# A change to a kernel

A Trainium2 kernel in raw Bass for eight cores. Each change is traced through the code before it is run; then its result is given, and at the end why.

## The inputs

The reference program's inputs, by name, type and shape, before any split over the cores:

~~~text
L0_attn_x: float32 [8, 2048, 2048]
L0_attn_Wi: float32 [128, 2048]
L0_attn_Wo: float32 [2048, 128]
L0_attn_A_log: float32 [128, 16]
L0_attn_Wb: float32 [16, 128]
L0_attn_Wc: float32 [16, 128]
L0_attn_Wdt: float32 [128, 128]
L0_attn_b_dt: float32 [128]
L0_attn_Wg: float32 [128, 2048]
L0_ffn_w_norm: float32 [2048]
L0_ffn_w_gv: float32 [16384, 2048]
L0_ffn_w_out: float32 [2048, 8192]
~~~

## The kernel

This version passes the check below. Parts that the changes do not touch are left out, as marked.

~~~python
import contextlib
import itertools
import numpy as np
import concourse.bass as bass
import concourse.mybir as mybir
from concourse.bass_utils import run_bass_kernel_spmd
F32 = mybir.dt.float32
BF16 = mybir.dt.bfloat16
FP8 = mybir.dt.float8e4
FP16 = mybir.dt.float16
ALU = mybir.AluOpType
AF = mybir.ActivationFunctionType
AX = mybir.AxisListType
S = 2048
D = 2048
NSC = 128
KST = 16
H = 8192
TS = 512
NTS = S // TS
DC = D // 128
HC = H // 128
NT = S // 128
# ... lines 24 to 30 stand in the diff
NU = 2
NQS = 10
NW = 3
NSET = 2 * HC
GATE, VAL = 1, 0
PB, PD, PC, PA = range(4)
CH = (("P1", PA, "A11", "B11", True), ("P7", PD, "S3", "T3", True),
      ("P2", PB, "A12", "B21", True), ("P6", PA, "S2", "T2", False),
      ("P4", PD, "A22", "T4", False), ("P3", PC, "S4", "B22", True),
      ("P5", PA, "S1", "T1", False))
OX = (("P1", PA, "A11", "B11"), ("P7", PD, "S3", "T3"), ("P2", PB, "A12", "B21"),
      ("P4", PD, "A22", "T4"), ("P6", PA, "S2", "T2"), ("P3", PC, "S4", "B22"),
      ("P5", PA, "S1", "T1"))
FOLD = ((PA, 0, 0), (PD, 3, 1), (PB, 0, 2), (PD, 2, 3), (PA, 2, 4), (PC, 1, 5), (PA, 1, 6),
        (PA, 3, 6))
FOLD_PREV = {2: 0, 4: 3, 6: 5, 7: 1}
FOLD_END = (2, 4, 6, 7)
UOP = ("A11", "A21", "S3", "A12", "A22", "S1", "S2", "S4")
URUN = {"A11": 0, "S3": 1, "A12": 2, "A22": 3, "S2": 4, "S4": 5, "S1": 6}
WROW = {"B11": 0, "B22": 1, "B21": 2, "B12": 3, "T1": 4, "T2": 5, "T4": 6, "T3": 7}
NRUN = 32
NPAIR = 16
NUS = 11
AOP = {"A11": 0, "A12": 1, "A22": 2, "S1": 3, "S2": 4, "S3": 5, "S4": 6}
SUM, SSQ, MU, MU2, VAR, SD, RS, V1, V2, SD2, RI, GM, HM, RH, SR, SUMB = range(16)
def n_sign(jp, h, i):
    p = (0, 2, 1, 3)[i] if jp == 0 else i
    return 4 * (2 * jp + (h == VAL)) + p + 1
def n_wsum(jp, h, name):
    return 4 * (2 * jp + (h == VAL)) + {"S3": 1, "S1": 2, "S2": 3, "S4": 4}[name]
def n_prod(n, name):
    order = ("P1", "P2", "P7", "P6", "P4", "P3", "P5") if n == 0 else tuple(c[0] for c in CH)
    return 7 * n + order.index(name) + 1
def n_snap(n, name):
    return 4 * n + ("p1", "p7", "u2", "u4").index(name) + 1
def n_gate(n, v):
    return 2 * (n // 2) + v + 1
def front_loads():
    seq = [("wi",), ("wg",)] + [("xq", 0, c) for c in range(4)] + [("wo",)]
    g = [0]
    def act(n=1):
        for _ in range(n):
            if g[0] < 2 * HC - 2:
                seq.append(("act", g[0]))
                g[0] += 1
    def dve(keep=False):
        if g[0] < 2 * HC - (0 if keep else 2):
            seq.append(("keep" if keep else "dve", g[0]))
            g[0] += 1
    act(2)
    for t in range(NSTEP + 22):
        q, k = divmod(t, KST)
        if t < NSTEP and q + 1 < NTS and k in (1, 3, 5, 7):
            seq.append(("xq", q + 1, (k - 1) // 2))
        act(2 if t < NSTEP and t % 4 == 3 else 1)
        if t >= NSTEP + 8:
            dve()
    for _ in range(NTS):
        dve()
        act()
    while g[0] < 2 * HC - 2:
        act()
        dve()
    dve(True)
    dve(True)
    return seq
ABS_SETS = 44
def out_jobs(n):
    if n == ABS_SETS - 2:
        return 2 * HC - 6 * (ABS_SETS // 2 - 1)
    if n % 2:
        return 1 if n < ABS_SETS - 2 or n in (61, 77, 93, 109, 117) else 0
    if n >= NSET - 2:
        return 0
    return 5 if n < ABS_SETS else 3
WPASS = [int(c) for c in "00101010101010010101010101010111"]
def wpair(M):
    p = WPASS[M]
    return p, WPASS[:M].count(p)
def has_base(i):
# ... lines 111 to 134 left out
    return plan
UNIT_RUNS = [0, 0, 0, 3, 3, 3, 2, 3, 3, 2, 3, 3, 2, 3, 2]
def unit_range(r):
    a = sum(UNIT_RUNS[:r])
    return range(a, a + (UNIT_RUNS[r] if r < len(UNIT_RUNS) else 0))
def opair(G):
    return G if G < 8 else (G - 9) % 8
def n_om(r, x):
    return 7 * r + x + 1
def n_cb(r, k):
    return 8 * r + k + 1
def ulist(m):
    G, l = divmod(m, 8)
    return 2 * opair(G) + (l // 2) % 2, 4 * (G // 8) + 2 * (l // 4) + l % 2
def ustage(m):
    return m if m < 5 else (m - 5) % 3
def uturn(m):
    return 1 if m < 5 else (m - 5) // 3 + 1 + (ustage(m) < 3)
def n_ra(m):
    return m // 2 + 1
def n_rd(m):
    return (m + 1) // 2
def wslot(dp, x):
    return (0, 1, 2, 4, 5, 6, 3)[x] if dp == 0 else 7 + x
def half_loads():
    seq, o = [], 0
    for n in range(NSET):
        jp, s = divmod(n, 4)
        if n == 0:
            seq += [("gv", 0, VAL, i) for i in (0, 2, 1, 3)]
        if s in (1, 3) and jp + 1 < HC // 2:
            seq += [("gv", jp + 1, GATE if s == 1 else VAL, i) for i in range(4)]
        for i in range(out_jobs(n)):
            seq.append(("out", o))
            o += 1
    return seq
G_TILES = [(j, h) for j in range(2, HC) for h in (1, 0)] + [(0, 0), (1, 0), (0, 1), (1, 1)]
def build_program():
    nc = bass.Bass("TRN2", target_bir_lowering=False)
    st = contextlib.ExitStack()
    def din(name, shape):
        return nc.dram_tensor(name, shape, F32, kind="ExternalInput").ap()
    xq = din("xq", [NTS, 4, 128, 4 * TS])
    xn = din("xn", [NT, 128, D])
    wiT = din("wiT", [128, DC * NSC])
    wgT = din("wgT", [128, DC * NSC])
    wdtT = din("wdtT", [NSC, NSC])
    wbT = din("wbT", [NSC, KST])
    wcT = din("wcT", [NSC, KST])
    woT = din("woT", [NSC, D])
    alog = din("alog", [NSC, KST])
    bdt = din("bdt", [NSC, 1])
    wnrep = din("wnrep", [1, D])
    wgvt = din("wgvt", [HC, 2, 128, DC * 128])
    woutT = din("woutT", [HC, 128, D])
    out = nc.dram_tensor("out", [NT, 128, D], F32, kind="ExternalOutput").ap()
    u_sp = nc.dram_tensor("u_sp", [NT, HC // 2, 128, 256], F32, kind="Internal").ap()
    y_sp = nc.dram_tensor("y_sp", [NSC, S], F32, kind="Internal").ap()
    wo_sp = nc.dram_tensor("wo_sp", [NSC, D], BF16, kind="Internal").ap()
    qo_sp = nc.dram_tensor("qo_sp", [2, 8, 2, 128, 16, 256], BF16, kind="Internal").ap()
    r_sp = nc.dram_tensor("r_sp", [8, 2, 128, 4 * TS], F32, kind="Internal").ap()
    def sb(stack, name, shape, dt, side="left"):
        return stack.enter_context(nc.sbuf_tensor(name, shape, dt, side=side))
    def ps(stack, name, shape, dt=F32):
        return stack.enter_context(nc.psum_tensor(name, shape, dt))
    onesf = sb(st, "onesf", [128, 128], F32)
    identf = sb(st, "identf", [128, 128], F32)
    identb = sb(st, "identb", [128, 128], BF16)
    magn = sb(st, "magn", [128, 1], F32)
    magp = sb(st, "magp", [128, 1], F32)
    epsc = sb(st, "epsc", [128, 1], F32)
    nega = sb(st, "nega", [NSC, KST], F32)
    bdt_s = sb(st, "bdt_s", [NSC, 1], F32)
    accg = sb(st, "accg", [128, 2 * HC], F32)
    acco = sb(st, "acco", [128, 2 * HC], F32)
    red2 = sb(st, "red2", [128, 2], F32)
    wsc = sb(st, "wsc", [128, 8], F32)
    st1 = sb(st, "st1", [128, 16 * NT], F32)
    hcl = sb(st, "hcl", [128, NT], F32)
    c1c = sb(st, "c1c", [128, NT], F32)
# ... lines 215 to 223 stand in the diff
    wi_s = sb(sB, "wi_s", [128, DC * NSC], BF16, "right")
    wg_s = sb(sB, "wg_s", [128, DC * NSC], BF16, "right")
    wdt_s = sb(sB, "wdt_s", [NSC, NSC], BF16, "right")
    wdt_f = sb(sB, "wdt_f", [NSC, NSC], F32, "right")
    wbc_f = sb(sB, "wbc_f", [NSC, 2 * KST], F32, "right")
    wbc_b = sb(sB, "wbc_b", [NSC, 2 * KST], BF16, "right")
    alog_s = sb(sB, "alog_s", [NSC, KST], F32, "right")
    carry = sb(sB, "carry", [NSC, KST], F32, "right")
    zbf = sb(sB, "zbf", [NSC, 2 * TS], BF16, "right")
    gsil = sb(sB, "gsil", [NSC, 2 * TS], F32, "right")
    dt_s = sb(sB, "dt_s", [NSC, 2 * TS], F32, "right")
    w_s = sb(sB, "w_s", [NSC, 2 * TS], F32, "right")
    sp2 = sb(sB, "sp2", [NSC, TS], F32, "right")
    ak = sb(sB, "ak", [NSC, 3 * TS], F32, "right")
    uk = sb(sB, "uk", [NSC, 2 * TS], F32, "right")
    stk = sb(sB, "stk", [NSC, 2 * TS], F32, "right")
    pk = sb(sB, "pk", [NSC, 2 * TS], F32, "right")
    yf = sb(sB, "yf", [NSC, TS], F32, "right")
# ... lines 242 to 248 stand in the diff
    c1b = sb(sQ, "c1b", [128, S], F32, "right")
    sA.close()
    Tb = sb(sQ, "Tb", [128, 3 * 8 * TS], FP16, "right")
    sA = contextlib.ExitStack()
    dg = sb(sA, "dg", [128, 2 * TS], F32)
    sA.close()
    sR.close()
    sF = contextlib.ExitStack()
    wop = sb(sF, "wop", [128, NW * 7 * 1024], FP8)
    wa21 = sb(sF, "wa21", [128, 1024], FP8)
    sn = sb(sF, "sn", [128, 4 * TS], F32)
    sg = sb(sF, "sg", [128, 4 * TS], F32)
    Mx = sb(sF, "Mx", [128, S], F32)
    ub = sb(sF, "ub", [128, NU * 2 * TS], F32)
    qs = sb(sF, "qs", [128, NQS * 1024], FP8)
    sF.close()
    s2 = contextlib.ExitStack()
    lt1 = sb(s2, "lt1", [128, 4 * TS], F32)
    wqF = sb(s2, "wqF", [128, 6 * 16 * TS], FP8)
    lt0 = sb(s2, "lt0", [128, 4 * TS], F32)
    s2.close()
    sQ.close()
    pA = contextlib.ExitStack()
    pz = ps(pA, "pz", [NSC, TS])
    pg = ps(pA, "pg", [NSC, TS])
    pb = ps(pA, "pb", [NSC, TS])
    pc = ps(pA, "pc", [NSC, TS])
    py = ps(pA, "py", [NSC, TS])
    pwo = ps(pA, "pwo", [128, 2 * TS])
    ptr = ps(pA, "ptr", [128, D // 2], BF16)
    pA.close()
    pF = contextlib.ExitStack()
    pvg = ps(pF, "pvg", [128, 8 * TS])
    pF.close()
    def sem(name):
        return st.enter_context(nc.semaphore(name))
    s_small, s_wn, s_ysp, s_y0 = sem("small"), sem("wn"), sem("ysp"), sem("y0")
    s_const, s_vconst, s_wdt, s_nega0, s_nega = (sem(n) for n in (
        "const", "vconst", "wdt", "nega0", "nega"))
    rfull = [sem(f"rfull{i}") for i in range(RING)]
    rfree = [sem(f"rfree{i}") for i in range(RING)]
    xfull = [sem(f"xfull{i}") for i in range(NX)]
    s_zg, s_zb, s_gs, s_dtm, s_ln, s_dt, s_w = (sem(n) for n in (
        "zg", "zb", "gs", "dtm", "ln", "dt", "w"))
    s_ak, s_uk, s_st, s_p, s_pb, s_pc, s_yacc, s_cy = (sem(n) for n in (
        "ak", "uk", "st", "p", "pb", "pc", "yacc", "cy"))
    s_yf, s_ybf, s_pwo, s_add, s_sq, s_var, s_v2, s_rt, s_rnd, s_qb, s_ptr, s_q1 = (
        sem(n) for n in ("yf", "ybf", "pwo", "add", "sq", "var", "v2", "rt", "rnd", "qb", "ptr",
                         "q1"))
    s_T, s_dg, s_cm, s_c1, s_red, s_tot, s_mean = (sem(n) for n in (
        "T", "dg", "cm", "c1", "red", "tot", "mean"))
    s_act, s_dve, s_pool = sem("act"), sem("dve"), sem("pool")
    hfull = [sem(f"hfull{i}") for i in range(NHALF)]
    s_ts, s_tsd, s_sign, s_wsum, s_oabs, s_qo, s_so = (sem(n) for n in (
        "ts", "tsd", "sign", "wsum", "oabs", "qo", "so"))
    ufree = [sem(f"us{i}") for i in range(NU)]
    ofree = [sem(f"os{i}") for i in range(NQS)]
    s_tw, s_wnp, s_wnc = sem("tw"), sem("wnp"), sem("wnc")
    s_pr, s_sn, s_x, s_yc, s_g, s_silu, s_u, s_ua, s_mx0, s_mx = (sem(n) for n in (
        "pr", "sn", "x", "yc", "g", "silu", "u", "ua", "mx0", "mx"))
    s_ored, s_otot, s_ord = sem("ored"), sem("otot"), sem("ord")
    wfull = [sem(f"wf{i}") for i in range(14)]
    ust = [sem(f"ust{i}") for i in range(5)]
    ltin = [sem(f"lnt{i}") for i in range(2)]
    rin = [sem(f"rin{i}") for i in range(3)]
    rout = [sem(f"rout{i}") for i in range(2)]
    outd = [sem(f"out{i}") for i in range(3)]
    uin = [sem(f"uin{i}") for i in range(2)]
    uout = [sem(f"uout{i}") for i in range(2)]
    s_y0b, s_wo2, s_om, s_cb, s_yl, s_mu, s_q2d, s_us, s_tu, s_sq2, s_xl, s_last = (sem(n) for n in (
        "y0b", "wo2", "om", "cb", "yl", "mu", "q2d", "us", "tu", "sq2", "xl", "last"))
# ... lines 320 to 326 stand in the diff
    R0 = -(len(FL) - 2) % RING
    def rslot(m):
        return (R0 + m) % RING
    def rturn(m):
        return (m - (rslot(m) - R0) % RING) // RING + 1
    HL = half_loads()
    HM_ = {what: m for m, what in enumerate(HL)}
    def hslot(m):
        return (4 + m) % NHALF
    def hturn(m):
        return (m - (hslot(m) - 4) % NHALF) // NHALF + 1
    def hap(m):
        return ring[:, hslot(m) * 1024:(hslot(m) + 1) * 1024]
    def col(kind, i, n=1):
        return st1[:, kind * NT + i:kind * NT + i + n]
    def half(buf, q):
        return buf[:, (q % 2) * TS:(q % 2 + 1) * TS]
    def akb(t):
        return ak[:, (t % 3) * TS:(t % 3 + 1) * TS]
    def rs(i):
        return res[:, (i % NX) * D:(i % NX + 1) * D]
    def qbi(i):
        return qb[:, (i % 2) * D:(i % 2 + 1) * D]
    xbf = q1[:].bitcast(BF16)
    def xb(q, c):
        return xbf[:, (q * DC + 4 * c) * TS:(q * DC + 4 * c + 4) * TS]
    T_OF = (Ta, Tb)
    def bop(p, name):
        B = lambda kh, q: q1[:, ((2 * p + q) * DC + 8 * kh) * TS:
                             ((2 * p + q) * DC + 8 * kh + 8) * TS]
        if name[0] == "T" and name != "T4":
            i = int(name[1]) - 1
            return T_OF[p][:, i * 8 * TS:(i + 1) * 8 * TS]
        return {"B11": B(0, 0), "B12": B(0, 1), "T4": B(0, 1), "B21": B(1, 0),
                "B22": B(1, 1)}[name]
    def n_T(p, name):
        return 4 * p + {"T3": 1, "T1": 2, "T2": 3, "T4": 4}[name]
    def aop(jp, h, name):
        c = ((2 * jp + (h == VAL)) % NW * 7 + AOP[name]) * 1024
        return wop[:, c:c + 1024]
    def wsrc(jp, h, i):
        return wgvt[2 * jp + i // 2, h][:, (i % 2) * 1024:(i % 2 + 1) * 1024]
    def osrc(i):
        return woutT[i // 2][:, (i % 2) * 1024:(i % 2 + 1) * 1024]
    def tsrc(i):
        (p, c), k = wpair(i // 4), i % 4
        h = k in (1, 3)
        return woutT[32 * p + c + (16 if k in (1, 2) else 0)][:, h * 1024:(h + 1) * 1024]
    def qsl(i):
        return qs[:, (i % NQS) * 1024:(i % NQS + 1) * 1024]
    def n_wfree(jp, h):
        if h == GATE:
            return n_prod(4 * (jp - 2) + 3, "P5") if jp >= 2 else 0
        return n_prod(4 * (jp - 1) + 2, "P5") if jp >= 1 else 0
    def bank(h, b):
        c = ((0 if h == GATE else 4) + b) * TS
        return pvg[:, c:c + TS]
    def bank2(h, b):
        c = ((0 if h == GATE else 4) + b) * TS
        return pvg[:, c:c + 2 * TS]
    def snap_of(i):
        return sn[:, i * TS:(i + 1) * TS]
    def two(buf, v):
        return buf[:, 2 * v * TS:(2 * v + 2) * TS]
    def ubm(m):
        return ub[:, (m % NU) * 2 * TS:(m % NU + 1) * 2 * TS]
    def four(ap):
        return ap.rearrange("p (j t w) -> p j t w", j=2, t=4)
    def quarter(n, v):
        return 2 * ((n // 2) % 2) + v
    s2b = c1b
    yr, wo2 = ring[:, 3072:4096].bitcast(BF16), ring[:, 4096:5120].bitcast(BF16)
    lt2 = ring[:, 3072:5120]
    ta32 = Ta[:, 0:4 * D].bitcast(F32)
    dg2 = ta32[:, D:2 * D]
    wst = Ta[:, 6144:8192].bitcast(FP8)
    q18 = q1[:].bitcast(FP8)
    uslots = [Ta[:, 8192:10240], Ta[:, 10240:12288], Tb[:, 8192:10240], Tb[:, 10240:12288],
              Tb[:, 4096:6144], Tb[:, 6144:8192], Tb[:, 0:2048], Tb[:, 2048:4096],
              Ta[:, 0:2048], Ta[:, 4096:6144], Ta[:, 2048:4096]]
    def uop(G, name):
        return uslots[(8 * G + UOP.index(name)) % NUS]
    def wop2(i):
        o, i = (q18, i) if i < 8 else (wqF, i - 8)
        return o[:, i * 8192:(i + 1) * 8192]
    def stc(m):
        k = ustage(m)
        return ring[:, k * 1024:(k + 1) * 1024] if k < 3 else q1[
            :, 12288 + (k - 3) * 2048:12288 + (k - 2) * 2048].bitcast(F32)
    def lts(r):
        return ((lt0[:], lt1[:])[r % 2] if r < 16 else (lt0[:], lt1[:], lt2)[(r - 16) % 3])
    def ltb(r, b):
        return lts(r)[:, b * TS:(b + 1) * TS]
    def obank(r, b):
        return bank(GATE if r % 2 == 0 else VAL, b)
    def rbank(k, b):
        return bank(GATE, ((PB, PD), (PB, PC))[k][b])
    def unit_bank(t):
        return wst[:, (t % 2) * 2048:(t % 2 + 1) * 2048]
    def n_us(G, name):
        return 4 * G + {"S3": 1, "S1": 2, "S2": 3, "S4": 4}[name]
    def round_wait(e, m):
        e.wait_ge(s_q2, n_ra(m))
        if m >= 1:
            e.wait_ge(s_q2d, n_rd(m))
    def slot_wait(e, G, k):
        idx = 8 * G + k
        if idx >= NUS:
            g, name = (idx - NUS) // 8, UOP[(idx - NUS) % 8]
            if name == "A21":
                e.wait_ge(s_us, 4 * g + 2)
            else:
                e.wait_ge(s_om, n_om(2 * g + 1, URUN[name]))
        elif idx < 2:
            e.wait_ge(s_pr, n_prod(NSET - 3, "P5"))
        elif idx < 8:
            e.wait_ge(s_pr, n_prod(NSET - 1, ("P7", "P6", "P5")[idx // 2 - 1]))
        elif idx == 9:
            e.wait_ge(s_rows, 4)
        else:
            e.wait_ge(s_yr, 1 if idx == 8 else 2)
    def wn_bank(c):
        return (pwo[:, 0:TS], pwo[:, TS:2 * TS], pb[:], pc[:])[c]
    def tile_step(t):
        now = divmod(t - 16, 8) if 16 <= t < 16 + NT * 4 else (None, None)
        old = divmod(t - 24, 8) if t >= 24 and (t - 24) % 8 < 6 and (t - 24) // 8 < NT // 2 else (
            None, None)
        return now, old
    LASTS = NSTEP + 22
    def sp_program(e):
        src = {"wi": lambda w: wiT, "wg": lambda w: wgT, "wo": lambda w: woT,
               "xq": lambda w: xq[w[1], w[2]]}
        for m, what in enumerate(FL):
            if rturn(m) > 1:
                e.wait_ge(rfree[rslot(m)], rturn(m) - 1)
            e.dma_start(out=rap[rslot(m)], in_=src[what[0]](what) if what[0] in src
                        else wgvt[G_TILES[what[1]]]).then_inc(rfull[rslot(m)], 16)
        for m, what in enumerate(HL):
            if 1 <= m <= 4:
                e.wait_ge(s_sign, n_sign(0, GATE, hslot(m)))
            elif m > 4:
                half_free(e, HL[m - NHALF])
            half_load(e, m, what)
        for m in range(len(HL) - NHALF, len(HL)):
            half_free(e, HL[m])
        for i in range(NU):
            e.wait_ge(ufree[i], 16 * sum(m % NU == i for m in range(HC)))
        for m in range(3):
            load_u(e, m)
        e.dma_start(out=wo2, in_=wo_sp).then_inc(s_wo2, 16)
        for i in range(118, 128):
            e.wait_ge(ofree[i % NQS], 16 * n_all(i))
        load_x(e, 0)
        e.wait_ge(s_pr, n_prod(NSET - 3, "P5"))
        load_w(e, 0, 0, 0)
        e.dma_start(out=ta32[:, 0:1024], in_=y_sp[:, 0:1024]).then_inc(s_y0, 16)
        load_w(e, 0, 0, 1)
        for m in (3, 4):
            load_u(e, m)
        load_w(e, 0, 0, 2)
        e.dma_start(out=ta32[:, 1024:2048], in_=y_sp[:, 1024:2048]).then_inc(s_y0b, 16)
        e.wait_ge(s_pr, n_prod(NSET - 1, "P1"))
        load_w(e, 0, 0, 3)
        e.wait_ge(s_pr, n_prod(NSET - 1, "P2"))
        load_w(e, 0, 0, 4)
        for m in range(5, 8):
            load_u(e, m)
        e.wait_ge(s_pr, n_prod(NSET - 1, "P4"))
        load_w(e, 0, 0, 5)
        round_wait(e, 4)
        load_w(e, 0, 0, 6)
        e.wait_ge(s_pr, n_prod(NSET - 1, "P3"))
        load_w(e, 0, 1, 0)
        e.wait_ge(s_pr, n_prod(NSET - 1, "P5"))
        load_x(e, 1)
        load_w(e, 0, 1, 1)
        e.wait_ge(s_x, NSET)
        e.wait_ge(s_yc, NSET)
        load_w(e, 0, 1, 2)
        load_u(e, 8)
        e.wait_ge(s_mx, NSET)
        load_w(e, 0, 1, 3)
        load_u(e, 9)
        e.wait_ge(s_tr2, 2)
        load_w(e, 0, 1, 4)
        e.wait_ge(s_ua, NSET)
        for i in range(NU):
            e.wait_ge(ufree[i], 16 * sum(m % NU == i for m in range(NSET)))
        load_w(e, 0, 1, 5)
        load_w(e, 0, 1, 6)
        load_u(e, 10)
        for m in (11, 12):
            load_u(e, m)
        load_x(e, 2)
        for m in range(13, 19):
            load_u(e, m)
        load_u(e, 19)
        load_x(e, 3)
        for m in range(20, 23):
            load_u(e, m)
        for r in range(3, 14):
            load_u(e, 4 * r + 11)
            load_u(e, 4 * r + 12)
            load_x(e, r + 1)
            load_u(e, 4 * r + 13)
            load_u(e, 4 * r + 14)
        load_u(e, 67)
        w_again(e, 14, 0)
        load_u(e, 68)
        w_again(e, 14, 1)
        load_x(e, 15)
        w_again(e, 14, 2)
        load_u(e, 69)
        w_again(e, 14, 3)
        load_u(e, 70)
        w_again(e, 14, 4)
        w_again(e, 14, 5)
        load_u(e, 71)
        w_again(e, 14, 6)
        load_u(e, 72)
        w_again(e, 15, 0)
        load_u(e, 73)
        w_again(e, 15, 1)
        load_u(e, 74)
# ... lines 551 to 620 left out
    def pe_program(e):
        def zg_mm(q, c):
            m = FM[("xq", q, c)]
            e.wait_ge(rfree[rslot(m)], rturn(m))
            if c == 0:
                if q == 0:
                    e.wait_ge(rfree[rslot(1)], rturn(1))
# ... lines 628 to 646 left out
        def wo_mm(i, h):
# ... lines 648 to 650 left out
            if i == 0 and h == 0:
                m = FM[("wo",)]
                e.wait_ge(rfree[rslot(m)], rturn(m))
# ... lines 654 to 660 left out
        def trans(i, h):
# ... lines 662 to 665 left out
            for k in range(8):
                r = e.transpose(ptr[:, k * 128:(k + 1) * 128],
                                qbi(i)[:, (8 * h + k) * 128:(8 * h + k + 1) * 128], identb[:])
            r.then_inc(s_ptr, 1)
# ... lines 670 to 683 left out
        for t in range(LASTS):
# ... lines 685 to 701 left out
            (g, s), (go, so) = tile_step(t)
# ... lines 703 to 712 left out
            if go is not None:
                a, b = 2 * go, 2 * go + 1
                if 1 <= so < 5:
                    trans(*((a, 0), (a, 1), (b, 0), (b, 1))[so - 1])
# ... lines 717 to 858 left out
    def dve_program(e):
# ... lines 860 to 868 left out
        def cast(what, o):
            m = FM[what]
            e.wait_ge(rfull[rslot(m)], 16 * rturn(m))
            e.tensor_copy(out=o, in_=rap[rslot(m)]).then_inc(rfree[rslot(m)], 1)
        def abs_tile(kind):
# ... lines 874 to 878 left out
            e.wait_ge(rfull[rslot(m)], 16 * rturn(m))
            r = e.tensor_reduce(out=accg[:, i:i + 1], in_=rap[rslot(m)], axis=AX.X, op=ALU.add,
                                apply_absolute_value=True)
            if kind == "dve":
                r.then_inc(rfree[rslot(m)], 1)
            else:
                keep_n.append(mark(r))
        g_order = [(m, w[1]) for m, w in enumerate(FL) if w[0] in ("dve", "keep")]
# ... lines 887 to 943 left out
        def add_res(i, h):
            r = rs(i)[:, h * 1024:(h + 1) * 1024]
# ... lines 946 to 950 left out
        def mean(i0):
# ... lines 952 to 954 left out
            done(e.tensor_scalar_mul(out=c(MU), in0=c(SUM), scalar1=1.0 / D))
            done(e.tensor_mul(out=c(MU2), in0=c(MU), in1=c(MU)))
        def stats(i0):
            c = lambda k: col(k, i0, 2)
            e.wait_ge(s_sq, i0 + 2)
            e.scalar_tensor_tensor(out=c(VAR), in0=c(SSQ), scalar=1.0 / D, in1=c(MU2),
# ... lines 961 to 968 left out
        def g_of(i):
            if i == 0:
                e.wait_ge(s_wnc, 4)
            e.wait_ge(s_sq, i + 1)
            done(e.scalar_tensor_tensor(out=rs(i), in0=rs(i), scalar=col(MU, i), in1=wnb[:],
                                        op0=ALU.subtract, op1=ALU.mult))
            g_marks[i] = mark(e.tensor_reduce(out=col(GM, i), in_=rs(i), axis=AX.X, op=ALU.max,
# ... lines 976 to 987 left out
        def round_up(i):
            e.tensor_scalar(out=rs(i), in0=rs(i), scalar1=col(SR, i), scalar2=MAGIC, op0=ALU.mult,
# ... lines 990 to 1007 left out
        for t in range(LASTS):
# ... lines 1009 to 1013 left out
            (g, s), (go, so) = tile_step(t)
# ... lines 1015 to 1035 left out
            if go is not None and so == 0:
                round_up(2 * go + 1)
# ... lines 1038 to 1066 left out
        last_act = max(m for m, w in enumerate(FL) if w[0] == "act")
        e.wait_ge(rfree[rslot(last_act)], rturn(last_act))
# ... lines 1069 to 1071 left out
        done(e.tensor_scalar(out=wsc[:, 0:1], in0=pwo[:, 0:1], scalar1=1.0 / (2 * H * D),
# ... lines 1073 to 1136 left out
        def mean_out():
            e.wait_ge(s_otot, 1)
            e.tensor_scalar(out=wsc[:, 3:4], in0=bank(GATE, PC)[:, 0:1], scalar1=1.0 / (H * D),
# ... lines 1140 to 1259 left out
        def ln_stats(G):
# ... lines 1261 to 1266 left out
            done(e.tensor_scalar_mul(out=c(MU), in0=c(SUM), scalar1=1.0 / D))
# ... lines 1268 to 1272 left out
            e.scalar_tensor_tensor(out=c(VAR), in0=c(SSQ), scalar=1.0 / D, in1=c(MU2),
# ... lines 1274 to 1284 left out
        for i in (0, 2):
            a = ring[:, i * 1024:(i + 1) * 1024]
# ... lines 1287 to 1414 left out
            fold(r, 0)
            if ahead:
                mul(m + 2)
            if r >= 18 and r % 2 == 0:
                ln_stats(G - 1)
            fold(r, 1)
            for t in itertools.islice(todo, 1):
                unit(t)
            if r >= 18 and r % 2 == 0:
                ln_out(G - 1)
            fold(r, 2)
            if ahead:
                mul(m + 3)
                round_here(m + 3)
            fold(r, 3)
            for t in itertools.islice(todo, 1):
                unit(t)
            if ahead and r % 2:
                usum(G + 1, "S1")
                usum(G + 1, "S2")
            elif ahead:
                usum(G + 1, "S3")
            fold(r, 4)
            if ahead and r % 2:
                usum(G + 1, "S4")
            fold(r, 5)
            for t in todo:
                unit(t)
            fold(r, 6)
            if r >= 16:
                fold(r, 7)
        ln_stats(NPAIR - 1)
        ln_out(NPAIR - 1)
    def act_program(e):
        n_chain = [0]
        def done(r):
            n_chain[0] += 1
            r.then_inc(s_act, 1)
            e.wait_ge(s_act, n_chain[0])
        g_order = [(m, w[1]) for m, w in enumerate(FL) if w[0] == "act"]
        g_next = [0]
        def abs_tile(n=1):
            for _ in range(n):
                if g_next[0] >= len(g_order):
                    return
                m, i = g_order[g_next[0]]
                g_next[0] += 1
                e.wait_ge(rfull[rslot(m)], 16 * rturn(m))
                e.activation(out=rap[rslot(m)], in_=rap[rslot(m)], func=AF.Abs,
                             accum_out=accg[:, i:i + 1]).then_inc(rfree[rslot(m)], 1)
        def xload(i):
            if i < NT:
                e.dma_start(out=rs(i), in_=xn[i]).then_inc(xfull[i % NX], 16)
        def zg_out(q):
            e.wait_ge(s_zg, q + 1)
            if q >= 2:
                e.wait_ge(s_pc, 16 * (q - 1))
            e.copy(out=half(zbf, q), in_=pz[:]).then_inc(s_zb, 1)
            if q >= 2:
                e.wait_ge(s_yf, q - 1)
            e.activation(out=half(gsil, q), in_=pg[:], func=AF.Silu).then_inc(s_gs, 1)
        def softplus(q):
            d = half(dt_s, q)
            e.wait_ge(s_dtm, q + 1)
            if q == 0:
                e.wait_ge(s_small, 80)
            if q >= 2:
                e.wait_ge(s_ak, 16 * (q - 1))
            e.activation(out=d, in_=pg[:], func=AF.Relu, bias=bdt_s[:])
            if q >= 1:
                e.wait_ge(s_dt, q)
            done(e.activation(out=sp2[:], in_=pg[:], func=AF.Abs, bias=bdt_s[:]))
            r = e.activation(out=sp2[:], in_=sp2[:], func=AF.Exp, scale=-1.0)
            if q == 0:
                n_chain[0] += 1
                r.then_inc(s_act, 1)
                e.activation(out=nega[:], in_=alog_s[:], func=AF.Exp).then_inc(s_nega0, 1)
                e.wait_ge(s_act, n_chain[0])
            else:
                done(r)
# ... lines 1495 to 1503 stand in the diff
            e.wait_ge(s_v2 if k else s_var, i0 // 2 + 1)
            if i0 == 0 and k == 0:
                e.wait_ge(s_vconst, 4)
            e.activation(out=c(SD2 if k else SD), in_=c(V2 if k else VAR), func=AF.Sqrt,
                         bias=epsc[:]).then_inc(s_rt, 1)
        def round_down(i):
            e.wait_ge(s_rnd, i + 1)
            if i >= 2:
                e.wait_ge(s_ptr, 2 * (i - 2) + 2)
            e.activation(out=qbi(i), in_=rs(i), func=AF.Identity, bias=magn[:]).then_inc(s_qb, 1)
        def trans_out(i, h):
            ts, c0 = i // 4, (i % 4) * 128
            o = q1[:, (ts * DC + 8 * h) * TS:(ts * DC + 8 * h + 8) * TS].rearrange(
                "p (k w) -> p k w", k=8)[:, :, c0:c0 + 128]
            e.wait_ge(s_ptr, 2 * i + h + 1)
            e.copy(out=o, in_=ptr.ap().rearrange("p (k w) -> p k w", k=8)).then_inc(s_q1, 1)
        for i in range(NX):
            xload(i)
        e.wait_ge(s_wnp, 4)
        for c in range(4):
            e.copy(out=wnb[:, c * TS:(c + 1) * TS], in_=wn_bank(c)).then_inc(s_wnc, 1)
        zg_out(0)
        softplus(0)
        abs_tile(2)
        for t in range(LASTS):
            q, k = divmod(t, KST)
            if t < NSTEP and q + 1 < NTS:
                if k == 10:
# ... lines 1532 to 1548 stand in the diff
                    round_down(a + so)
                    e.wait_ge(s_qb, a + so + 1)
                    xload(a + so + NX)
                else:
                    trans_out(*((a, 0), (a, 1), (b, 0), (b, 1))[so - 2])
        for b in range(NTS):
            abs_tile(1)
            if b == 0:
                e.wait_ge(s_yacc, NSTEP)
                e.wait_ge(s_ysp, 16 * (NTS + 1))
            e.wait_ge(s_cm, b + 1)
            e.copy(out=c1b[:, b * TS:(b + 1) * TS], in_=(pb, pc)[b % 2][:]).then_inc(s_c1, 1)
        while g_next[0] < len(g_order):
            abs_tile(1)
        e.wait_ge(s_mean, 1)
        def sign(jp, h, i, a):
            o = aop(jp, h, ("A11", "A12", None, "A22")[i]) if i != 2 else wa21[:]
            if i == 2 and (jp, h) != (0, GATE):
                e.wait_ge(s_wsum, n_wsum(jp, h, "S1") - 4)
            if i == 0 and n_wfree(jp, h):
                e.wait_ge(s_pr, n_wfree(jp, h))
            e.activation(out=o, in_=a, func=AF.Sign, bias=magn[:], saturate=False).then_inc(
                s_sign, 1)
        n_scaled = [2]
        def tern(jp, h, i):
            n_scaled[0] += 1
            e.wait_ge(s_ts, n_scaled[0])
            sign(jp, h, i, hap(HM_[("gv", jp, h, i)]))
        def abs_out(i):
            m = HM_[("out", i)]
            e.wait_ge(hfull[hslot(m)], 16 * hturn(m))
            e.activation(out=hap(m), in_=hap(m), func=AF.Abs,
                         accum_out=acco[:, i:i + 1]).then_inc(s_oabs, 1)
        def store_base(i):
            (p, c), k = wpair(i // 4), i % 4
            e.wait_ge(s_qo, i + 1)
            e.dma_start(out=qo_sp[p, k, :, :, c, :].rearrange("d p w -> p d w"),
                        in_=qsl(i).bitcast(BF16).rearrange("p (d w) -> p d w", d=2)).then_inc(
                            ofree[i % NQS], 16)
        def store_sums(M):
            z = wpair(M)[1]
            for n, k in enumerate((0, 3, 1, 2)):
                i = 4 * M + k
                e.wait_ge(s_tw, 4 * z + n + 1)
                e.dma_start(out=qo_sp[0, 4 + k, :, :, z, :].rearrange("d p w -> p d w"),
                            in_=qsl(i).bitcast(BF16).rearrange("p (d w) -> p d w", d=2)).then_inc(
                                ofree[i % NQS], 16)
        def tern_out(i):
            m = HM_[("out", 2 * HC + i)]
            e.wait_ge(hfull[hslot(m)], 16 * hturn(m))
            if i == 0:
                e.wait_ge(s_so, 1)
            r = e.activation(out=hap(m), in_=hap(m), func=AF.Identity, scale=wsc[:, 4:5],
                             bias=magp[:])
            n_chain[0] += 1
            r.then_inc(s_act, 1)
            if i >= 1 and has_base(i - 1):
                store_base(i - 1)
            if i >= 9 and (i - 9) % 4 == 0 and WPASS[(i - 9) // 4] == 0:
                store_sums((i - 9) // 4)
            e.wait_ge(s_act, n_chain[0])
            if i >= NQS:
                e.wait_ge(ofree[i % NQS], 16 * n_before(i))
            e.activation(out=qsl(i), in_=hap(m), func=AF.Sign, bias=magn[:],
                         saturate=False).then_inc(s_qo, 1)
        SN = {"p1": (0, "P1", PA), "u2": (1, "P6", PA), "u4": (2, "P5", PA), "p7": (3, "P7", PD)}
        def snap(n, name):
            i, prod, b = SN[name]
            e.wait_ge(s_pr, n_prod(n, prod))
            if n >= 1:
                e.wait_ge(s_x if i < 2 else s_yc, n)
            e.copy(out=snap_of(i), in_=bank(1 - n % 2, b)).then_inc(s_sn, 1)
        def through(n, v):
            h, m, q = 1 - n % 2, 2 * (n // 2) + v, quarter(n, v)
            if h == GATE:
                e.wait_ge(s_g, n_gate(n, v))
                e.activation(out=two(sg, v), in_=two(sg, v), func=AF.Silu).then_inc(s_silu, 1)
            else:
                e.wait_ge(s_u, m + 1)
                e.dma_start(out=u_sp[4 * q:4 * q + 4, n // 4].rearrange("t p w -> p t w"),
# ... lines 1629 to 1647 left out
        for x, i in enumerate((0, 2, 1, 3)):
# ... lines 1649 to 1652 left out
            sign(0, GATE, i, ring[:, i * 1024:(i + 1) * 1024])
# ... lines 1654 to 1697 left out
        def squares(r, k):
# ... lines 1699 to 1707 left out
            e.activation(out=wst[:, 0:1024].bitcast(BF16), in_=ltb(r, blk), func=AF.Square,
# ... lines 1709 to 1751 left out
    def pool_program(e):
# ... lines 1753 to 1763 left out
        e.wait_ge(rfree[rslot(m)], rturn(m))
# ... lines 1765 to 1777 left out
        for t in range(LASTS):
            q, k = divmod(t, KST)
            if t < NSTEP and q + 1 < NTS and k in (1, 3, 5, 7):
                c = (k - 1) // 2
                m = FM[("xq", q + 1, c)]
                e.wait_ge(rfull[rslot(m)], 16 * rturn(m))
                e.tensor_copy(out=xb(q + 1, c), in_=rap[rslot(m)]).then_inc(rfree[rslot(m)], 1)
# ... lines 1785 to 1797 left out
        for i in (1, 3):
            scale(ring[:, i * 1024:(i + 1) * 1024])
# ... lines 1800 to 1845 left out
    st.close()
    return nc
def kernel(L0_attn_x, L0_attn_Wi, L0_attn_Wo, L0_attn_A_log, L0_attn_Wb,
# ... lines 1849 to 1856 left out
    shared = {
# ... lines 1858 to 1860 left out
        "wnrep": f(a(L0_ffn_w_norm).reshape(1, D)),
        "wgvt": f(W4.transpose(1, 0, 4, 3, 2).reshape(HC, 2, 128, DC * 128)),
        "woutT": f(a(L0_ffn_w_out).T.reshape(HC, 128, D)),
# ... lines 1864 to 1866 left out
    for b in range(B):
# ... lines 1868 to 1870 left out
        m["xn"] = f(x[b]).reshape(NT, 128, D)
        in_maps.append(m)
    res = run_bass_kernel_spmd(nc, in_maps, core_ids=list(range(B)))
    out = np.empty((B, S, D), np.float32)
    for b in range(B):
        out[b] = np.asarray(res.results[b]["out"]).reshape(S, D)
    return out
~~~

## The check

Each version is built for the chip and then run in the instruction-level simulator with its race detector on. The run must end, and the outputs must be finite and agree with the reference within bounds. A version can fail by a data race, a semaphore race, a deadlock, NaN or inf, wrong values, a read of memory that it has not written, or a refusal by the build. The simulator fills memory that was never written with NaN and refuses most reads of bytes that still belong to an earlier tile.

## Change 1, to the kernel above

~~~diff
--- before.py
+++ after.py
@@ -24,7 +24,7 @@
 EPS = 1e-5
 QB = 127.0
 MAGIC = 12582912.0
-RING = 4
+RING = 5
 NX = 4
 NSTEP = NTS * KST
 NHALF = 5
@@ -215,9 +215,12 @@
     c2c = sb(st, "c2c", [128, NT], F32)
     sQ = contextlib.ExitStack()
     q1 = sb(sQ, "q1", [128, NTS * DC * TS], FP16)
+    sW = contextlib.ExitStack()
+    ringw = sb(sW, "ringw", [128, RING * 2048], F32)
+    sW.close()
     ring = sb(sQ, "ring", [128, NHALF * 1024], F32)
     sR = contextlib.ExitStack()
-    ringb = sb(sR, "ringb", [128, 2 * 2048], F32)
+    ringb = sb(sR, "ringb", [128, RING * 2048 - NHALF * 1024], F32)
     sA = contextlib.ExitStack()
     sB = contextlib.ExitStack()
     wo_s = sb(sA, "wo_s", [NSC, D], BF16)
@@ -242,7 +245,6 @@
     ybf = sb(sA, "ybf", [NSC, 2 * TS], BF16)
     res = sb(sA, "res", [128, NX * D], F32)
     qb = sb(sA, "qb", [128, 2 * D], BF16)
-    sqj = sb(sA, "sqj", [128, D], BF16)
     wnb = sb(sA, "wnb", [128, D], F32)
     sB.close()
     Ta = sb(sQ, "Ta", [128, 3 * 8 * TS], FP16, "right")
@@ -320,7 +322,7 @@
     s_tr2, s_red2, s_dgs, s_rows, s_s2b, s_yr = (sem(n) for n in (
         "tr2", "red2", "dgs", "rows", "s2b", "yr"))
     s_q2, s_var2, s_sd2, s_fin = (sem(n) for n in ("q2", "var2", "sd2", "fin"))
-    rap = [ring[:, 0:2048], ring[:, 2048:4096], ringb[:, 0:2048], ringb[:, 2048:4096]]
+    rap = [ringw[:, i * 2048:(i + 1) * 2048] for i in range(RING)]
     FL = front_loads()
     FM = {what[:2] if what[0] in ("act", "dve", "keep") else what: m
           for m, what in enumerate(FL)}
@@ -1495,9 +1497,9 @@
             e.activation(out=sp2[:], in_=sp2[:], func=AF.Ln, bias=1.0).then_inc(s_ln, 1)
         def square(i):
             e.wait_ge(s_add, 2 * i + 2)
-            if i >= 1:
-                e.wait_ge(s_sq, i)
-            e.activation(out=sqj[:], in_=rs(i), func=AF.Square,
+            if i >= 2:
+                e.wait_ge(s_ptr, 2 * (i - 2) + 2)
+            e.activation(out=qbi(i), in_=rs(i), func=AF.Square,
                          accum_out=col(SSQ, i)).then_inc(s_sq, 1)
         def root(i0, k):
             c = lambda kind: col(kind, i0, 2)
@@ -1532,17 +1534,17 @@
                     zg_out(q + 1)
                 elif k == 11:
                     softplus(q + 1)
+            (g, s), (go, so) = tile_step(t)
+            if s == 3:
+                square(2 * g)
+            elif s == 5:
+                square(2 * g + 1)
             abs_tile(2 if t < NSTEP and t % 4 == 3 else 1)
-            (g, s), (go, so) = tile_step(t)
             if g is not None:
                 if s == 6:
                     root(2 * g, 0)
                 elif s == 7:
                     root(2 * g, 1)
-                elif s == 2:
-                    square(2 * g)
-                elif s == 4:
-                    square(2 * g + 1)
             if go is not None:
                 a, b = 2 * go, 2 * go + 1
                 if so < 2:
~~~

### Trace

1. The diff by hunks.
 - RING goes from 4 to 5: slot count, `R0`, `rslot`, `rturn`, lists `rfull` and `rfree`.
 - `ringw` is a closed overlay of RING * 2048 fp32; `ring` keeps NHALF * 1024; `ringb` goes from 4096 to 5120 fp32.
 - `sqj` (2048 bf16) is removed from `sA`.
 - `rap` is now five views of `ringw`.
 - `square` writes `qbi(i)` instead of `sqj`, and its `s_sq` wait becomes an `s_ptr` wait from i = 2.
 - In the ACT loop, `square` moves from s = 2 and 4, after `abs_tile`, to s = 3 and 5, before it.

2. Space and placement. `ringw` takes 5 * 2048 * 4 = 40960 bytes. `ring` is 20480 bytes and `ringb` 5120 * 4 = 20480, so ring plus ringb covers the same 40960 bytes, starting where `sW` started. The left stack grows by 4096 bytes through `ringb` and shrinks by 4096 through `sqj`. `wnb` therefore keeps its address, while `wo_s` through `qb` move up by 4096. The peak with `sA` open is unchanged. After `sA.close()`, `dg` starts 4096 bytes higher, over `wo_s` as before. No refusal for space follows.

3. Does `qb` as the scratch of `square` collide with the transposes? For g = 1, `square(2)` runs at t = 16 + 8 + 3 = 27 and waits `s_ptr >= 2`, both transposes of tile 0. At t = 27, go = 0 and so = 3; PE issued `trans(0,0)` and `trans(0,1)` at so = 1 and 2, so the last reads of that half of `qb` are covered. `square(3)` at t = 29 waits `s_ptr >= 4`, given by `trans(1,1)` at so = 4. For the last, `square(15)` at g = 7, t = 77, the wait is `s_ptr >= 28`, tile 13, with go = 6 and so = 5. The WAR is closed by `e.wait_ge(s_ptr, 2 * (i - 2) + 2)`.

4. Can that new wait deadlock? PE's `trans(b,1)` may need ACT to have emptied `ptr` of (b,0). ACT runs `trans_out` for (a,0), (a,1), (b,0), (b,1) at so = 2, 3, 4, 5. `square(2g)` at so = 3 needs only the transposes of a, and (a,0) was emptied at so = 2. `square(2g+1)` at so = 5 needs `trans(b,1)`, and (b,0) was emptied at so = 4. Each prerequisite stands earlier in the ACT queue.

5. Does `round_down(i)` meet the scratch write in `qbi(i)`? It waits `s_rnd >= i + 1`, and the rounding chain starts from `e.wait_ge(s_sq, i + 1)` in `g_of`, which the square increments on completion. So the scratch write has finished, and the transposes that read `qb` follow the rewritten values. The dropped `s_sq` wait protected only the single `sqj` buffer; with two halves, the earlier square of the same half precedes the `s_ptr` of tile i-2. This closes.

6. The ring's end. `R0 = -(len(FL) - 2) % RING` puts len-2 in slot 0 and len-1 in slot 1. These are the two "keep" tiles, still at `ring[:, 0:2048]` and `ring[:, 2048:4096]`, where `sign(0, GATE, i, ring[:, i * 1024:...])` reads them. Going backwards, len-3 is in slot 4, len-4 in slot 3, len-5 in slot 2. The keep layout holds.

7. What bytes does the half ring take over? `hap(m)` is `ring[:, hslot(m) * 1024:...]` with `hslot(m) = (4 + m) % 5`. For m = 0 this is slot 4, columns 4096 to 5120 of `ring`. In the earlier version the `rap` views inside `ring` ended at column 4096, so these columns were never a target of the FL loads. Now `rap[2] = ringw[:, 4096:6144]`, and its first half is exactly those bytes.

8. What orders the first half load after the last use of slot 2? The SP loop says:
 `if 1 <= m <= 4: e.wait_ge(s_sign, ...)`, then `elif m > 4: half_free(...)`, then `half_load(e, m, what)`.
 For m = 0 neither branch runs. The body of `half_load` is in left-out lines and is untouched by the diff; no printed wait stands for m = 0.

9. Could the FL waits on the same SP queue cover it? Each load m waits for the release of the previous turn of its own slot, that is tile m-5. The last loads wait as follows: len-5 for len-10, len-4 for len-9, len-3 for len-8, len-2 for len-7, len-1 for len-6. The release of len-5 itself would be awaited only by a load numbered len, which does not exist. So SP may issue the DMA for ("gv", 0, VAL, 0) as soon as len-6 is released.

10. Who still uses slot 2 then? Tile len-5 is among the act and dve tiles that precede the two keeps in `front_loads`. If it is an act tile, ACT reads `rap[2]` and writes it in place with Abs; if a dve tile, `tensor_reduce` reads it. Neither is ordered before the new DMA. Its own load is also not known to have landed: that is `rfull[2]`, which SP does not await. The Trainium skill's DMA page says completion is not FIFO per issuing engine and that a semaphore wait is the only ordering, so the SP queue does not help. Earlier consumption of len-6 by one engine says nothing of the later len-5.

11. Do the later half loads suffer too? Those for m = 1 to 4 target slots 0 to 3 after `s_sign`, within the keep tiles, so they are ordered. `wop` now lies over slots 2 to 4 of the old ring, but `sign` starts on ACT after `e.wait_ge(s_mean, 1)`, which follows the sums over all the tiles. Only m = 0 is bare.

12. Weighing. The `qb` reuse and the placement close. The missing order in steps 8 to 10 exists on every schedule: a DMA write to columns 4096 to 5120 against the load and the reads of tile len-5. A race detector should report it before wrong sums reach an output. The forecast is a data race, with the unseen body of `half_load` as the only doubt.

Verdict before the run: it fails with a data race (chance of passing: 6 in 100).

### Result

The version failed with a data race.

~~~text
RaceCondition: Single-core race (core 0)
WRITE(ring) without proper synchronization with prior op WRITE(ringw) that updates rfull2 to 464, but this WRITE only waited on rfull2 >= 448. Both are SDMA packets (numbered per (queue, engine) ring, over the whole run, in the order their producers registered them): prior is packets on HWDGE queue of SP (qSPDynamicHW) engines 0,1,2,3,4,5,6,7,8,9,10,11,12,13,14,15 (#142 on engine 0); current is packets on HWDGE queue of SP (qSPDynamicHW) engines 0,1,2,3,4,5,6,7,8,9,10,11,12,13,14,15 (#147 on engine 0): same ring (engine 0), but no packet from #142 up to (not including) #147 carries DMB or WB,  [cut]
Prior Instruction I-25794 :  SP DMACopy out=[dt.float32@ringw_set+4096:[[10240, 128], [1, 2048]]] in=[dt.float32@wgvt_set+33030144:[[2048, 128], [1, 2048]]] queue=qSPDynamicHW mode=Copy oob_is_err=True cce_op=AluOpType.bypass single_packet=False ant_dge_precooked=True  update:S[rfull2]+=16
Current Instruction I-25803 :  SP DMACopy out=[dt.float32@ring_set+4096:[[5120, 128], [1, 1024]]] in=[dt.float32@wgvt_set:[[2048, 128], [1, 1024]]] queue=qSPDynamicHW mode=Copy oob_is_err=True cce_op=AluOpType.bypass single_packet=False ant_dge_precooked=True  update:S[hfull4]+=16
~~~

## Trying a fix

Steps 8 to 10 found this fault. `rfull2` to 464 is turn 29 of tile 142, `len(FL) - 5`; SP has waited only for 448, turn 28. The repair must make half load 0 wait for tile 142's release in `rfree[2]`, which follows both its landing and its use.

~~~diff
--- before.py
+++ after.py
@@ -465,5 +465,8 @@
                         else wgvt[G_TILES[what[1]]]).then_inc(rfull[rslot(m)], 16)
         for m, what in enumerate(HL):
-            if 1 <= m <= 4:
+            if m == 0:
+                last = len(FL) - RING
+                e.wait_ge(rfree[rslot(last)], rturn(last))
+            elif 1 <= m <= 4:
                 e.wait_ge(s_sign, n_sign(0, GATE, hslot(m)))
             elif m > 4:
~~~

Tile 142 is an act tile, so ACT's in-place Abs waits for `rfull[2]` at 464 and then raises `rfree[2]` to 29. The new wait orders the half load after both. It should not deadlock, because ACT needs no half load before that tile. No space changes. The remaining risk is a second fault in left-out lines, such as a buffer that now overlies shifted bytes of `sA`; the printed orders through `s_mean` make that unlikely. Chance of passing: 86 in 100.

The patched version read memory that it had not written, or went out of bounds.

~~~text
RuntimeError: Attempt to read data for sbuf tensor ring (id: 24) accessed memory that's potentially conflicting with
  - ringw (line 197, 
~~~

### A second try, on top of the first

The first race is no longer reported; behind it stood a second fault. The message, cut after `ringw (line 197,`, refuses a read through `ring` of bytes that may still belong to `ringw`. The changed `rap` loads the two keep tiles, 145 and 146, through `ringw[:, 0:4096]`. `half_loads` holds only VAL tiles of pair 0, so nothing rewrites its GATE tiles through `ring` before DVE takes `ring` at i = 0 and 2, Pool scales 1 and 3, and ACT signs all four. The `rap` line set this off; earlier it named `ring` itself. A repair must read these bytes under the name that loaded them. Slot 2 crosses the end of `ring`, so `rap` cannot return to `ring`; the three printed consumers must all use `ringw`. Step 6 checked only the addresses.

~~~diff
--- before.py
+++ after.py
@@ -1289,5 +1289,5 @@
         plan = wsum_plan()
         for i in (0, 2):
-            a = ring[:, i * 1024:(i + 1) * 1024]
+            a = ringw[:, i * 1024:(i + 1) * 1024]
             e.tensor_scalar(out=a, in0=a, scalar1=wsc[:, 1:2], scalar2=MAGIC, op0=ALU.mult,
                             op1=ALU.add).then_inc(s_tsd, 1)
@@ -1656,5 +1656,5 @@
             else:
                 e.wait_ge(s_ts, i // 2 + 1)
-            sign(0, GATE, i, ring[:, i * 1024:(i + 1) * 1024])
+            sign(0, GATE, i, ringw[:, i * 1024:(i + 1) * 1024])
         for n in range(NSET):
             snap(n, "p1")
@@ -1802,5 +1802,5 @@
             scale(hap(m))
         for i in (1, 3):
-            scale(ring[:, i * 1024:(i + 1) * 1024])
+            scale(ringw[:, i * 1024:(i + 1) * 1024])
         for i in (0, 2, 1, 3):
             scale_half(0, VAL, i)
~~~

Load, scaling and sign of the keep tiles now all name `ringw`, at unchanged addresses. Half loads 1 to 4 rewrite those bytes through `ring` only after `s_sign`, and half load 0 writes columns 4096 to 5120, which no keep read touches. No count or space changes. The risk is a left-out line that still reads a keep tile through `ring`, or an ownership record coarser than bytes; both seem less likely than a pass. Chance of passing: 84 in 100.

The patched version passed the check.

The run confirms that the new wait orders half load 0 and that the keep reads are accepted; the patched version was not run on a chip. The wait cures the race and keeps the change; the renamed reads and in-place writes address the same bytes, so the second try only answers the simulator's rule and changes nothing that a chip would do. "`rap` cannot return to `ring`" and "must all use `ringw`" are false: only slot 2 crosses `ring`'s end, so slots 0 and 1 could be loaded through `ring`. SP waited on `rfree[2]`; the 448 came through a consumer.

## Why change 1 failed

A DMA that rewrites bytes of an earlier load, last used by another engine's compute, needs a semaphore wait that follows that load's landing and its last use. The passing kernel's `rap` used `ring` only up to column 4096, so the unguarded half load 0 was harmless there. A chip could be harmed too: the DMA page of the Trainium skill says two DMAs on one queue are not ordered in their writes; only the completion semaphore orders them.

The second fault has another rule, the simulator's: most reads are refused while their bytes still belong to an earlier tile. Equal addresses are not enough. For most reads, the buffer that loads the bytes and the buffer that reads them have to be the same one, or the reading one has to be written first. Before the change, `rap[0]` and `rap[1]` were views of `ring`, the name the keep reads used.

The trace in hindsight. Steps 7 to 10 decided the race: slot 2 overlaps half slot 4, m = 0 meets no wait, and the last loads wait only for len-10 to len-6. Step 6 is right about the addresses but stopped there. Its "The keep layout holds" missed that the keep tiles were now loaded through `ringw` and read through `ring`, which the first try's run refused. Step 12 carries the same omission where it counts the placement as closed. Step 11 is inexact in "`wop` now lies over slots 2 to 4 of the old ring": the old ring had no slot 4, and `wop` starts where `ringb` starts, column 5120 of `ringw`, so it covers only the second half of slot 2, then slots 3 and 4, and 1024 bytes beyond (21504 against 20480). Step 8 rested on the left-out body of `half_load`; the first result settles that no wait there closed the pair. Step 11's `s_mean` order rests partly on left-out lines; the patched version passed with it unchanged. Steps 3 to 5 on `qb` recount correctly.

To carry over. When a ring of load slots is regrown over a buffer that a second loading phase reuses, check the second phase's first load for a wait on the last consumer of every slot it overlaps, since an earlier layout may have made that wait unnecessary. Check also that each tile kept across the phases is read through the buffer that loaded it.
